# A change to a kernel

A Trainium2 kernel in raw Bass. Each change is traced through the code before it is run; then its result is given, and at the end why.

## The inputs

From the reference program:

~~~python
kernel_name = 'mk_flamingo_gated_d1_seqx_r8_32e749'
~~~

The reference program's inputs, by name, type and shape:

~~~text
x: float32 [16, 256, 128]
ctx_1024: float32 [16, 64, 128]
mask_1x1xSxS2_ik0: int32 [1, 1, 256, 64]
g_xattn: float32 [1]
g_ffn: float32 [1]
L0_xattn_wq: float32 [128, 128]
L0_xattn_bq: float32 [128]
L0_xattn_wk: float32 [128, 128]
L0_xattn_bk: float32 [128]
L0_xattn_wv: float32 [128, 128]
L0_xattn_bv: float32 [128]
L0_xattn_wo: float32 [128, 128]
L0_xattn_bo: float32 [128]
L0_ffn_router_w: float32 [128, 8]
L0_ffn_router_b: float32 [8]
L0_ffn_w1: float32 [8, 128, 1024]
L0_ffn_b1: float32 [8, 1024]
L0_ffn_w2: float32 [8, 512, 128]
L0_ffn_b2: float32 [8, 128]
~~~

## The kernel

This version passes the check below. Parts that the changes do not touch are left out, as marked.

~~~python
from contextlib import ExitStack
import concourse.bass as bass
from concourse import mybir
ALU = mybir.AluOpType
ACT = mybir.ActivationFunctionType
AX = mybir.AxisListType
F32 = mybir.dt.float32
F32R = mybir.dt.float32r
BF16 = mybir.dt.bfloat16
I32 = mybir.dt.int32
P = 128
MASKED = -(2.0 ** 100)
def need(eng, sem, value):
    if isinstance(value, int) and value <= 0:
        return
    eng.wait_ge(sem, value)
def gated_xattn_moe(nc, x, ctx_in, mask, g_xattn, g_ffn, wq, bq, wk, bk, wv, bv, wo, bo,
                    router_w, router_b, w1, b1, w2, b2, out):
    B, S, D = x.shape
    C = ctx_in.shape[1]
    H = 16
    DK = D // H
    E = router_w.shape[1]
    F2 = w1.shape[2]
    F = F2 // 2
    FB = F // P
    TB = S // P
    T = B * TB
    N = B * S
    G = 4
    HG = H // G
    SLOT = P // G
    H2 = H // 2
    PAIRS = H // 2
# ... lines 35 to 37 left out
    CT = T // CH
    FP = B // 2
    ROW = 2 * D + 8
    REGION = N + P
    FT = T + E - 1
    SPARE = FT - T
# ... lines 44 to 59 stand in the diff
            return stack.enter_context(nc.sbuf_tensor("sb_" + name, shape, dt))
        def sem(name):
            return stack.enter_context(nc.semaphore(name))
        ident = sb("ident", [P, P])
        identb = sb("identb", [P, P], BF16)
        before = sb("before", [P, P], BF16)
        ones_b = sb("ones_b", [P, P], BF16)
# ... lines 67 to 73 stand in the diff
        region0 = sb("region0", [P, E])
        region_int = sb("region_int", [P, E], I32)
        region_first = sb("region_first", [P, E])
        minus_half = sb("minus_half", [P, CT])
        pad_rows = sb("pad_rows", [P, ROW])
        w_q = sb("w_q", [P, D])
# ... lines 80 to 82 left out
        w_o = sb("w_o", [P, D])
        w_r = sb("w_r", [P, E])
        b_q = sb("b_q", [P, 1])
        b_k = sb("b_k", [P, 1])
        b_v = sb("b_v", [P, 1])
        b_vb = sb("b_vb", [P, P])
        b_o = sb("b_o", [P, D])
        bo_g = sb("bo_g", [P, D])
        b_r = sb("b_r", [P, E])
        gates = sb("gates", [P, 2])
# ... lines 93 to 95 left out
        b2_g = sb("b2_g", [P, E, D])
        b1_in_rows = sb("b1_in_rows", [E * F2 // P, P])
        b1T = sb("b1T", [P, E, F2 // P])
        xr = sb("xr", [P, T, ROW])
        ctx_sb = sb("ctx_sb", [P, B // 2, D])
        early = sb("early", [P, 4096])
        k4 = sb("k4", [P, B, HG, C])
        k8 = sb("k8", [P, B, H2, C], BF16)
        v_st = sb("v_st", [P, B, G, 64])
# ... lines 105 to 113 stand in the diff
        nmr1 = sb("nmr1", [P, T])
        neg1 = sb("neg1", [P, CT])
        ve1 = sb("ve1", [P, CT])
# ... lines 117 to 124 stand in the diff
        hold = sb("hold", [1, 1])
        st2 = sb("st2", [P, TB, 6])
# ... lines 127 to 148 left out
        r_sum = sb("r_sum", [1, FT])
        tile_expert = sb("tile_expert", [1, FT], I32)
# ... lines 151 to 157 stand in the diff
        fr = early[:, 2048:2048 + NR * ROW].rearrange("p (k r) -> p k r", k=NR)
        pT_flat = pT[:, :, :, :].rearrange("p q a s -> p q (a s)")
        pT_all = pT[:, :, :, :].rearrange("p q a s -> p (q a s)")
        kT = pT_all[:, 0:B * C].rearrange("p (b c) -> p b c", c=C)
        tile_i = pT_all[0:1, 1536:1536 + FT * E].bitcast(I32).rearrange("p (t e) -> p t e", e=E)
        steps_i = oT[0:1, 0:E * T].bitcast(I32).rearrange("p (e t) -> p e t", t=T)
# ... lines 164 to 170 stand in the diff
        fxT = h2T[:, :, 0:P]
        sig, hid = pT_flat[:, 0:2, :], pT_flat[:, 2:4, :]
# ... lines 173 to 175 left out
        psA = bank("A", 2)
        psB = [bank(f"B{g}") for g in range(G)]
# ... lines 178 to 197 stand in the diff
        a_psum, a_max, shift_hi, shift_ready, shift_psum, sm_ready = (
            sem(n) for n in ("a_psum", "a_max", "shift_hi", "shift_ready", "shift_psum", "sm_ready"))
        b_psum, p_ready, pv_done, inv_ready, o_ready = (
            sem(n) for n in ("b_psum", "p_ready", "pv_done", "inv_ready", "o_ready"))
        wo_psum, xb_ready, x2_ready, st2_done, mv2_ready, rstd2_ready, h_ready = (
            sem(n) for n in ("wo_psum", "xb_ready", "x2_ready", "st2_done", "mv2_ready", "rstd2_ready", "h_ready"))
        sigmoid_set = sem("sigmoid_set")
        t2_psum, t2_evac, lg_psum, lg_ready = (sem(n) for n in ("t2_psum", "t2_evac", "lg_psum", "lg_ready"))
        route_dve, onehot_ready, rank_psum, rank_read, region_ready, pos_ready, scattered = (
            sem(n) for n in ("route_dve", "onehot_ready", "rank_psum", "rank_read", "region_ready", "pos_ready", "scattered"))
        table_dve, table_ready, pad_ready, padded = (
# ... lines 209 to 220 left out
        FIRST, LAST = -2, B + 3
# ... lines 222 to 225 left out
        def has(b):
            return 0 <= b < B
        block = stack.enter_context(nc.Block())
        @block.sync
        def _(sp):
            sp.dma_start(ctx_sb[:, :, :], ctx_in.rearrange("(a b) k d -> (b k) a d", b=2)).then_inc(ctx_sem, 16)
            sp.dma_start(w_k[:, :], wk).then_inc(wk_sem, 16)
            xv = x.rearrange("b (t p) d -> p (b t) d", p=P)
            for c in range(CH):
# ... lines 235 to 240 stand in the diff
                             w1.rearrange("e d f -> d e f")[:, i * n:(i + 1) * n, :]).then_inc(w_big, 16)
                sp.dma_start(w_2[:, i * n:(i + 1) * n, :, :],
                             w2.rearrange("e (k p) d -> p e k d", p=P)[:, i * n:(i + 1) * n, :, :])\
                    .then_inc(w_big, 16)
            sp.wait_ge(const_pool, CONSTANTS)
# ... lines 246 to 256 stand in the diff
            def fetch(u, k):
                need(sp, stored[k], 16 * u)
                r = sp.value_load(tile_row[0:1, bass.ds(NR * u + k, 1)], min_val=0, max_val=ROWS - P)
                sp.dma_start(fr[:, k, :], routed[bass.ds(r, P), :]).then_inc(row_in[k], 16)
# ... lines 261 to 263 left out
        def _(pool):
# ... lines 265 to 286 left out
            def rstd(c):
                t0, t1 = c * CT, (c + 1) * CT
                pool.wait_ge(stats_done, 2 * CT * (c + 1))
                need(pool, rstd_ready, 2 * c)
                pool.tensor_scalar(neg1[:, :], mv1[:, t0:t1, 0], -1.0, None, ALU.mult).then_inc(rstd_step, 1)
                pool.tensor_scalar(ve1[:, :], mv1[:, t0:t1, 1], EPS, None, ALU.add).then_inc(rstd_step, 1)
                pool.wait_ge(rstd_step, 2 * c + 2)
# ... lines 294 to 314 stand in the diff
                b = t // TB
                pool.wait_ge(pos_ready, routed_by[b] + 1)
                pool.wait_ge(h_ready, t + 1)
                pool.wait_ge(const_pool, CONSTANTS)
                pool.indirect_dma_start(
                    routed[:, :], bass.IndirectOffsetOnAxis(ap=pos[:, t:t + 1], axis=0),
                    xr[:, t, :], None, bounds_check=ROWS - 1, oob_is_err=True).then_inc(scattered, 16)
            def rstd_2(b):
                par = b % 2
                pool.wait_ge(mv2_ready, TB * (b + 1))
                need(pool, h_ready, TB * (b - 1))
                need(pool, rstd2_ready, 2 * b)
                pool.tensor_scalar(neg2[:, :], mv2[:, par, :, 0], -1.0, None, ALU.mult).then_inc(rstd2_step, 1)
                pool.tensor_scalar(ve2[:, :], mv2[:, par, :, 1], EPS, None, ALU.add).then_inc(rstd2_step, 1)
                pool.wait_ge(rstd2_step, 2 * b + 2)
                pool.tensor_tensor(rstd2[:, par, :], ve2[:, :], minus_half[:, 0:TB], ALU.pow).then_inc(rstd2_ready, 1)
# ... lines 331 to 349 stand in the diff
                    pool.tensor_scalar(b2_g[:, :, :].rearrange("p e d -> p (e d)"),
                                       b2_g[:, :, :].rearrange("p e d -> p (e d)"), tanh_g[:, 1:2], None, ALU.mult)\
                        .then_inc(b2_ready, 1)
            while sent < T:
                scatter(sent)
                sent += 1
# ... lines 356 to 378 left out
        def _(act):
            act.dma_start(mask_i[:, :, :], mask.rearrange("a b (t p) c -> p (a b t) c", p=P)).then_inc(mask_sem, 16)
# ... lines 381 to 395 stand in the diff
                for half in range(2):
                    r0 = C * half
                    act.activation(v_st[r0:r0 + C, 4 * c:4 * c + 4, :, 16:48]
                                   .rearrange("p b g (k h d) -> p (b g) k h d", h=2, d=DK)[:, :, :, half, :],
                                   psB[c][r0:r0 + C, :].rearrange("p (n k h d) -> p n k h d", k=2, h=2, d=DK)
                                   [:, :, :, half, :], ACT.Copy).then_inc(v_ready, 1)
            def normalize(j):
                act.wait_ge(rstd_ready, 2 * (j // 2) + 2)
                need(act, t_psum, j - 1)
                for k in range(1, 4, 2):
                    t = 4 * j + k
                    act.activation(xh[:, j % 2, k, :], xr[:, t, 0:D], ACT.Identity, bias=nmr1[:, t:t + 1],
                                   scale=rstd1[:, t:t + 1]).then_inc(xh_act, 1)
            def turn_out(j):
                act.wait_ge(t_psum, j + 1)
# ... lines 411 to 429 stand in the diff
                    keys8(j + 1)
                if j >= 2 and j < 6:
                    values_in(j - 2)
# ... lines 433 to 439 stand in the diff
                for g in range(G):
                    act.wait_ge(b_psum, G * i + g + 1)
                    act.activation(pT[:, g, :, :].rearrange("p a s -> p (a s)"), psB[g][:, :], ACT.Exp, scale=SCALE)\
                        .then_inc(p_ready, 1)
            def norm2(b):
                par = b % 2
                act.wait_ge(rstd2_ready, 2 * b + 2)
                for k in range(TB):
                    t = TB * b + k
                    act.activation(xr[:, t, D:2 * D], xr[:, t, 0:D], ACT.Identity, bias=nmr2[:, par, k:k + 1],
                                   scale=rstd2[:, par, k:k + 1]).then_inc(h_ready, 1)
            def logits_out(b):
                act.wait_ge(lg_psum, b + 1)
                act.activation(lg_raw[:, TB * b:TB * (b + 1), :].rearrange("p t e -> p (t e)"), psB[0][:, 0:TB * E], ACT.Copy)\
                    .then_inc(lg_ready, 1)
            def turn2_out(b):
                act.wait_ge(t2_psum, b + 1)
                need(act, lg_psum, b - 1)
                act.activation(h2T[:, b % 2, :], psB[1][:, 0:S], ACT.Copy).then_inc(t2_evac, 1)
# ... lines 459 to 484 stand in the diff
                need(act, a_psum2, t - 1)
                act.activation(fxT[:, k, :], psB[2 + k][:, 0:P], ACT.Copy).then_inc(fx_ready, 1)
            def gates_of(t):
# ... lines 488 to 490 left out
                for f in range(FB):
                    act.activation(sig[:, k, f * P:(f + 1) * P], gate_bank(k)[:, f * P:(f + 1) * P], ACT.Sigmoid,
                                   bias=b1T[:, bass.ds(e, 1), FB + f:FB + f + 1].rearrange("p o f -> p (o f)"))\
# ... lines 494 to 502 left out
        def _(dve):
# ... lines 504 to 506 left out
            for k in range(2):
                for half in range(2):
                    c0 = 32 - 16 * k + DK * half
                    dve.memset(v_one[C * half:C * half + C, c0:c0 + DK], 1.0).then_inc(v_zero, 1)
            dve.wait_ge(const_pool, IDENT)
            dve.tensor_copy(identb[:, :], ident[:, :]).then_inc(const_dve, 1)
            dve.tensor_reduce(head_of_row[:, :], ident[:, :].rearrange("p (h d) -> p h d", d=DK), AX.X, ALU.add)\
                .then_inc(const_dve, 1)
            dve.wait_ge(const_dve, 2)
            dve.tensor_reduce(head4[:, :], head_of_row[:, :].rearrange("p (g h) -> p h g", h=HG), AX.X, ALU.add)\
# ... lines 517 to 535 stand in the diff
                for k in range(CT):
                    dve.bn_stats(stats[:, k, :], xr[:, c * CT + k, 0:D]).then_inc(stats_done, 1)
                dve.wait_ge(stats_done, 2 * CT * c + CT)
# ... lines 539 to 597 stand in the diff
            queries(7)
            dve.wait_ge(const_pool, CONSTANTS)
            dve.tensor_copy(rev_expert[:, :], rev_int[:, :]).then_inc(const_dve, 1)
            dve.tensor_copy(region0[:, :], region_int[:, :]).then_inc(const_dve, 1)
# ... lines 602 to 608 stand in the diff
                dve.reciprocal(inv[:, :], psO[:, S:2 * S]).then_inc(inv_ready, 1)
                dve.wait_ge(inv_ready, b + 1)
                need(dve, wo_psum, b)
                dve.tensor_tensor(oT[:, :], psO[:, 0:S], inv[:, :], ALU.mult).then_inc(o_ready, 1)
# ... lines 613 to 623 left out
            def statistics2(b):
                dve.wait_ge(x2_ready, b + 1)
                for k in range(TB):
                    dve.bn_stats(st2[:, k, :], xr[:, TB * b + k, 0:D]).then_inc(st2_done, 1)
            def moments2(b):
                dve.wait_ge(st2_done, TB * (b + 1))
                need(dve, rstd2_ready, 2 * (b - 1))
                for k in range(TB):
                    dve.bn_aggr(mv2[:, b % 2, k, :], st2[:, k, :]).then_inc(mv2_ready, 1)
# ... lines 633 to 643 stand in the diff
                t0, t1 = b0 * TB, b_end * TB
                nt = t1 - t0
                r = 7 * n
                dve.wait_ge(lg_ready, b_end)
                dve.tensor_tensor(lg[:, 0:nt, :], lg_raw[:, t0:t1, :], b_r[:, None, :].to_broadcast([P, nt, E]), ALU.add)\
                    .then_inc(route_dve, 1)
                dve.wait_ge(route_dve, r + 1)
                dve.tensor_reduce(lmax[:, 0:nt], lg[:, 0:nt, :], AX.X, ALU.max).then_inc(route_dve, 1)
# ... lines 652 to 662 left out
            def place(n):
# ... lines 664 to 676 left out
                with nc.allow_low_precision(reason="row numbers: integers below 2**24"):
                    dve.tensor_reduce(pos[:, t0:t1], slot1[:, 0:nt, :], AX.X, ALU.add).then_inc(pos_ready, 1)
            for i in range(FIRST, LAST + 2):
                if has(i - 1):
                    invert(i - 1)
                if has(i + 1):
                    maximum(i + 1, 0)
# ... lines 684 to 696 stand in the diff
                for n, (b0, b_end) in enumerate(GROUPS):
                    if choose_at[n] == i:
                        choose(n)
            dve.wait_ge(region_ready, len(GROUPS))
# ... lines 701 to 754 left out
        def _(pe):
            pe.wait_ge(const_pool, IDENT)
            pe.wait_ge(ctx_sem, 16)
            for c in range(2):
                for k in range(4):
                    last = pe.transpose((psO, psY)[c][:, k * P:(k + 1) * P], ctx_sb[:, 4 * c + k, :], ident[:, :])
# ... lines 761 to 783 stand in the diff
                last.then_inc(t_psum, 1)
            def project(j):
                pe.wait_ge(t_evac, j + 1)
                need(pe, q_ready, j - 1)
                pe.matmul(psA[:, (j % 2) * 512:(j % 2 + 1) * 512], w_q[:, :], turned[:, j % 2, :], start=True, stop=True)\
                    .then_inc(q_psum, 1)
            def project_values(c):
# ... lines 791 to 797 stand in the diff
            pe.wait_ge(k_evac, 1)
            for j in range(FP):
                turn_in(j)
                if j >= 1:
# ... lines 802 to 808 stand in the diff
                    pe.transpose(psB[0][:, 0:E * F2 // P], b1_in_rows[:, :], ident[0:E * F2 // P, 0:E * F2 // P])
                    pe.matmul(psB[0][:, P:2 * P], b_vb[:, :], w_o[:, :], start=True, stop=True).then_inc(bo_psum, 1)
            project(FP - 1)
            def maxima(b, t):
                need(pe, a_max, TB * b + t)
                pe.wait_ge(qm_ready, b // 2 + 1)
                for hf in range(2):
                    r = slice(C * hf, C * hf + C)
                    pe.matmul(psA[:, hf * 512:(hf + 1) * 512], qm[r, b, t * P:(t + 1) * P],
                              k8[r, b, :, :].rearrange("p h k -> p (h k)"), start=True, stop=False,
                              tile_position=(C * hf, 0))
                for hf in range(2):
                    r = slice(C * hf, C * hf + C)
                    last = pe.matmul(psA[:, hf * 512:(hf + 1) * 512], maskT[r, t * P:(t + 1) * P],
                                     identb[r, None, C * hf:C * hf + C].to_broadcast([C, H2, C]), start=False, stop=True,
                                     tile_position=(C * hf, 0))
                last.then_inc(a_psum, 1)
            def scores(b):
# ... lines 827 to 834 left out
                for k in range(2):
                    for g in (3, 0, 2, 1):
                        r = slice(SLOT * g, SLOT * g + SLOT)
                        pe.matmul(psB[g][:, k * S:(k + 1) * S], k4[r, b, 2 * k:2 * k + 2, :].rearrange("p h k -> p (h k)"),
# ... lines 839 to 850 stand in the diff
                for k in range(2):
                    for g in range(G):
                        c0 = 32 - 32 * k
                        kept = (v_st[:, b, g, c0:c0 + 32], v_one[:, c0:c0 + 32])[c]
                        last = pe.matmul(psO[SLOT * g:SLOT * g + SLOT, c * S:(c + 1) * S], kept, pT[:, g, k, :],
                                         start=(k == 0), stop=(k == 1), tile_position=(0, SLOT * g))
                return last
            def output(b):
                pe.wait_ge(o_ready, b + 1)
                need(pe, sm_ready, min(b + 2, B))
                for t in range(TB):
                    last = pe.matmul(psY[:, t * D:(t + 1) * D], oT[:, t * P:(t + 1) * P], w_o[:, :], start=True, stop=True)
# ... lines 863 to 875 stand in the diff
                last.then_inc(lg_psum, 1)
            def ranks(n):
                b0, b_end = GROUPS[n]
                t0, t1 = b0 * TB, b_end * TB
# ... lines 880 to 886 stand in the diff
                    w = nt - k
                    last = pe.matmul(psB[2][:, (k + 1) * E:(nt + 1) * E], ones_b[:, :],
                                     onehot[:, t0 + k:t0 + k + 1, :].to_broadcast([P, w, E]), start=False, stop=(k == nt - 1),
                                     skip_group_check=True)
                last.then_inc(rank_psum, 1)
            def shifts(b):
# ... lines 893 to 915 stand in the diff
                    if place_at[n] == i:
# ... lines 917 to 930 stand in the diff
            pe.wait_ge(table_ready, 2)
            pe.wait_ge(w_big, W_BIG)
            def turn(t):
# ... lines 934 to 936 left out
                pe.transpose(psB[2 + k][:, 0:P], fr[:, j, D:2 * D], ident[:, :]).then_inc(fx_psum, 1)
            def up(t):
# ... lines 939 to 942 left out
                for c, done in ((1, g_psum), (0, a_psum2)):
                    for f in range(FB):
                        o = c * F + f * P
                        last = pe.matmul((up_bank, gate_bank)[c](k)[:, f * P:(f + 1) * P], w_1s[:, k, o:o + P], fxT[:, k, :], start=True, stop=True)
                    last.then_inc(done, 1)
            def down(t):
# ... lines 949 to 951 left out
                for f in range(FB):
                    pe.wait_ge(hid_ready, FB * t + f + 1)
                    last = pe.matmul((psO, psY)[k][:, 0:D], hid[:, k, f * P:(f + 1) * P],
# ... lines 955 to 984 left out
~~~

## The check

Each version is built for the chip and then run in the instruction-level simulator with its race detector on. The run must end, and the outputs must be finite and agree with the reference within bounds. A version can fail by a data race, a semaphore race, a deadlock, NaN or inf, wrong values, a read of memory that it has not written, or a refusal by the build. The simulator fills memory that was never written with NaN and refuses most reads of bytes that still belong to an earlier tile.

## Change 1, to the kernel above

~~~diff
--- before.py
+++ after.py
@@ -44,16 +44,17 @@
     ROWS = E * REGION + SPARE * P
     NO_TOKEN = 2 * N
     GT = 4 * TB
-    GROUPS = [(0, 3), (3, 6), (6, 9), (9, 11), (11, 12), (12, 13), (13, 15), (15, 16)]
+    GROUPS = [(0, 3), (3, 6), (6, 9), (9, 11), (11, 12), (12, 14), (14, 15), (15, 16)]
     routed_by = {}
     for n, (b0, b1_) in enumerate(GROUPS):
         for b in range(b0, b1_):
             routed_by[b] = n
-    LATE = B - 2
+    LATE = B - 3
     logits_at = {b: b + (3 if b < LATE else 2) for b in range(B)}
     choose_at = [logits_at[b_end - 1] for b0, b_end in GROUPS]
     place_at = [n + 1 for n in choose_at]
     routed = nc.dram_tensor("routed_rows", (ROWS, ROW), F32, kind="Internal").ap()
+    pad_block = routed[E * REGION:E * REGION + P, :].rearrange("(a b) r -> a (b r)", a=16)
     out_rows = out.rearrange("b s d -> (b s) d")
     with ExitStack() as stack:
         def sb(name, shape, dt=F32):
@@ -67,7 +68,10 @@
         head_of_row = sb("head_of_row", [P, H])
         head4 = sb("head4", [P, HG])
         head8 = sb("head8", [P, H2])
-        head_cols = sb("head_cols", [C + 32, PAIRS, P], BF16)
+        of_slot = sb("of_slot", [P, SLOT])
+        of_head = sb("of_head", [P, HG])
+        shift_cols = sb("shift_cols", [P, 2, P], BF16)
+        key_cols = sb("key_cols", [P, P], BF16)
         v_one = sb("v_one", [P, 2 * 32])
         rev_expert = sb("rev_expert", [P, E])
         rev_int = sb("rev_int", [P, E], I32)
@@ -105,9 +109,6 @@
         mask_i = sb("mask_i", [P, TB, C], I32)
         mask_b = sb("mask_b", [P, TB, 2, C], BF16)
         maskT = sb("maskT", [P, S], BF16)
-        seen = sb("seen", [P, TB, C])
-        some = sb("some", [P, TB])
-        some_b = sb("some_b", [P, TB], BF16)
         stats = sb("stats", [P, CT, 6])
         mv1 = sb("mv1", [P, T, 2])
         rstd1 = sb("rstd1", [P, T])
@@ -117,8 +118,8 @@
         qT = sb("qT", [P, B, S])
         qm = sb("qm", [P, B, S], BF16)
         top = sb("top", [P, 2, TB, H])
-        shift = sb("shift", [P, TB, 2, H], BF16)
-        sm = sb("sm", [C + 32, 2, S], BF16)
+        shift = sb("shift", [P, TB, P], BF16)
+        sm = sb("sm", [P, 2, S], BF16)
         pT = sb("pT", [P, G, 2, S])
         inv = sb("inv", [P, S])
         oT = sb("oT", [P, S])
@@ -151,7 +152,7 @@
         tile_row = sb("tile_row", [1, FT], I32)
         pad_i = sb("pad_i", [1, E], I32)
         NR = 6
-        ctxT = early[:, 0:2048].rearrange("p (b a c) -> p b a c", b=B, a=2)
+        ctxT = early[:, 0:2048].rearrange("p (b r c) -> p b r c", b=B, r=2)
         xh = early[:, 2048:3072].rearrange("p (j t d) -> p j t d", j=2, d=D)
         turned = early[:, 3072:4096].rearrange("p (j s) -> p j s", j=2)
         w_1s = early[:, 0:2 * F2].rearrange("p (k f) -> p k f", k=2)
@@ -164,7 +165,6 @@
         ctx_flat = ctx_sb[:, :, :].rearrange("p a d -> p (a d)")
         steps_f = ctx_flat[0:1, 0:E * T].rearrange("p (e t) -> p e t", t=T)
         tile_f = ctx_flat[0:1, 256:256 + FT * E].rearrange("p (t e) -> p t e", e=E)
-        q_keep = inv[:, :]
         over = early[0:1, 0:E * T].rearrange("p (e t) -> p e t", t=T)
         past = early[0:1, 256:256 + FT * E].rearrange("p (t e) -> p t e", e=E)
         jumps = early[0:1, 768:768 + FT * E].rearrange("p (t e) -> p t e", e=E)
@@ -178,20 +178,22 @@
         psO = bank("O")
         psY = bank("Y")
         psO16 = psO[:, :].bitcast(BF16)
+        shift_parts = shift[:, :, :].rearrange("p t (g x) -> p t g x", g=G)
+        tops = top[:, :, :, :].rearrange("p a t (g h) -> p a t g h", g=G)
         psY16 = psY[:, :].bitcast(BF16)
         ctx_sem, mask_sem, wk_sem, wv_sem, wqk_sem, w_in, w_big = (
             sem(n) for n in ("ctx_sem", "mask_sem", "wk_sem", "wv_sem", "wqk_sem", "w_in", "w_big"))
         x_in = [sem(f"x_in{c}") for c in range(CH)]
         const_pool, const_dve = sem("const_pool"), sem("const_dve")
         pads_in = sem("pads_in")
-        ctx_psum, ctx_evac, mask_dve, mask_psum, mask_evac = (
-            sem(n) for n in ("ctx_psum", "ctx_evac", "mask_dve", "mask_psum", "mask_evac"))
+        ctx_psum, ctx_evac, ctx_evac1, shift_zero, mask_dve, mask_psum, mask_evac = (
+            sem(n) for n in ("ctx_psum", "ctx_evac", "ctx_evac1", "shift_zero", "mask_dve", "mask_psum", "mask_evac"))
         k_psum, k_evac, k4_ready, k8_ready = (
             sem(n) for n in ("k_psum", "k_evac", "k4_ready", "k8_ready"))
         v_psum, v_ready, v_zero, wv_swapped = sem("v_psum"), sem("v_ready"), sem("v_zero"), sem("wv_swapped")
         tanh_done, bv_ready, bo_psum, bo_sum, bo_ready, b1_turned, b1_ready, b2_ready = (
             sem(n) for n in ("tanh_done", "bv_ready", "bo_psum", "bo_sum", "bo_ready", "b1_turned", "b1_ready", "b2_ready"))
-        stats_done, rstd_ready, xh_pool, xh_act = (sem(n) for n in ("stats_done", "rstd_ready", "xh_pool", "xh_act"))
+        stats_done, rstd_ready, xh_dve, xh_act = (sem(n) for n in ("stats_done", "rstd_ready", "xh_dve", "xh_act"))
         rstd_step, rstd2_step = sem("rstd_step"), sem("rstd2_step")
         t_psum, t_evac, q_psum, q_ready, qm_ready = (
             sem(n) for n in ("t_psum", "t_evac", "q_psum", "q_ready", "qm_ready"))
@@ -235,6 +237,15 @@
                 sp.dma_start(xr[:, c * CT:(c + 1) * CT, 0:D], xv[:, c * CT:(c + 1) * CT, :]).then_inc(x_in[c], 16)
                 if c == 0:
                     sp.dma_start(w_v[:, :], wv).then_inc(wv_sem, 16)
+            sp.dma_start(gates[:, 0:1], g_xattn.rearrange("(o n) -> o n", o=1).to_broadcast([P, 1])).then_inc(w_in, 16)
+            sp.dma_start(gates[:, 1:2], g_ffn.rearrange("(o n) -> o n", o=1).to_broadcast([P, 1])).then_inc(w_in, 16)
+            sp.dma_start(b_v[:, :], bv.rearrange("(d o) -> d o", o=1)).then_inc(w_in, 16)
+            sp.dma_start(b_o[:, :], bo.rearrange("(o n) -> o n", o=1).to_broadcast([P, D])).then_inc(w_in, 16)
+            sp.dma_start(w_o[:, :], wo).then_inc(w_in, 16)
+            sp.dma_start(w_r[:, :], router_w).then_inc(w_in, 16)
+            sp.dma_start(b_r[:, :], router_b.rearrange("(o n) -> o n", o=1).to_broadcast([P, E])).then_inc(w_in, 16)
+            sp.dma_start(b1_in_rows[:, :], b1.rearrange("e (k p) -> (e k) p", p=P)).then_inc(w_in, 16)
+            sp.dma_start(b2_g[:, :, :], b2.rearrange("(o e) d -> o e d", o=1).to_broadcast([P, E, D])).then_inc(w_big, 16)
             for i in range(W_PARTS):
                 n = E // W_PARTS
                 sp.dma_start(w_1[:, i * n:(i + 1) * n, :],
@@ -246,11 +257,11 @@
             for k in range(SPARE):
                 r0 = E * REGION + k * P
                 sp.dma_start(routed[r0:r0 + P, :], pad_rows[:, :]).then_inc(pads_in, 16)
+            sp.wait_ge(pads_in, 16 * SPARE)
             sp.wait_ge(pad_ready, 1)
             for e in range(E // 2):
                 r = sp.value_load(pad_i[0:1, e:e + 1], min_val=0, max_val=ROWS - P)
-                sp.dma_start(routed[bass.ds(r, P), :], pad_rows[:, :]).then_inc(padded, 16)
-            sp.wait_ge(pads_in, 16 * SPARE)
+                sp.dma_start(routed[bass.ds(r, P), :].rearrange("(a b) r -> a (b r)", a=16), pad_block).then_inc(padded, 16)
             sp.wait_ge(scattered, 16 * T)
             sp.wait_ge(padded, 16 * E)
             sp.wait_ge(table_ready, 2)
@@ -294,21 +305,11 @@
                 pool.tensor_tensor(rstd1[:, t0:t1], ve1[:, :], minus_half[:, :], ALU.pow).then_inc(rstd_ready, 1)
                 pool.wait_ge(rstd_ready, 2 * c + 1)
                 pool.tensor_tensor(nmr1[:, t0:t1], neg1[:, :], rstd1[:, t0:t1], ALU.mult).then_inc(rstd_ready, 1)
-            def normalize(j):
-                need(pool, t_psum, j - 1)
-                for k in range(0, 4, 2):
-                    t = 4 * j + k
-                    pool.tensor_scalar(xh[:, j % 2, k, :], xr[:, t, 0:D], mv1[:, t, 0:1], rstd1[:, t:t + 1],
-                                       ALU.subtract, ALU.mult).then_inc(xh_pool, 1)
             for c in range(CH):
                 rstd(c)
-                normalize(2 * c)
-                normalize(2 * c + 1)
             def add_bias(b):
                 pool.wait_ge(bo_ready, 1)
                 need(pool, t_psum, b // 2 + 1)
-                need(pool, xh_act, 2 * (b // 2 + 1))
-                pool.wait_ge(xh_pool, 2 * (b // 2 + 1))
                 pool.tensor_tensor(xr[:, b * TB:(b + 1) * TB, 0:D], xr[:, b * TB:(b + 1) * TB, 0:D],
                                    bo_g[:, None, :].to_broadcast([P, TB, D]), ALU.add).then_inc(xb_ready, 1)
             def scatter(t):
@@ -331,19 +332,20 @@
                 pool.wait_ge(rstd2_ready, 2 * b + 1)
                 pool.tensor_tensor(nmr2[:, par, :], neg2[:, :], rstd2[:, par, :], ALU.mult).then_inc(rstd2_ready, 1)
             ready, sent = 0, 0
-            for i in range(FIRST, LAST):
-                if has(i):
-                    add_bias(i)
-                room = 3 if i <= B else 2
-                while sent < ready and room:
-                    scatter(sent)
-                    sent += 1
-                    room -= 1
+            add_bias(0)
+            for i in range(1, LAST):
                 if has(i - 1):
                     rstd_2(i - 1)
                 for n, (b0, b_end) in enumerate(GROUPS):
                     if place_at[n] == i:
                         ready = b_end * TB
+                room = 3 if i < B else T
+                while sent < ready and room:
+                    scatter(sent)
+                    sent += 1
+                    room -= 1
+                if has(i):
+                    add_bias(i)
                 if i == 2:
                     pool.wait_ge(w_big, W_BIG)
                     pool.wait_ge(tanh_done, 1)
@@ -381,15 +383,6 @@
             act.dma_start(b_k[:, :], bk.rearrange("(d o) -> d o", o=1)).then_inc(wk_sem, 16)
             act.dma_start(w_q[:, :], wq).then_inc(wqk_sem, 16)
             act.dma_start(b_q[:, :], bq.rearrange("(d o) -> d o", o=1)).then_inc(wqk_sem, 16)
-            act.dma_start(gates[:, 0:1], g_xattn.rearrange("(o n) -> o n", o=1).to_broadcast([P, 1])).then_inc(w_in, 16)
-            act.dma_start(gates[:, 1:2], g_ffn.rearrange("(o n) -> o n", o=1).to_broadcast([P, 1])).then_inc(w_in, 16)
-            act.dma_start(b_v[:, :], bv.rearrange("(d o) -> d o", o=1)).then_inc(w_in, 16)
-            act.dma_start(b_o[:, :], bo.rearrange("(o n) -> o n", o=1).to_broadcast([P, D])).then_inc(w_in, 16)
-            act.dma_start(w_o[:, :], wo).then_inc(w_in, 16)
-            act.dma_start(w_r[:, :], router_w).then_inc(w_in, 16)
-            act.dma_start(b_r[:, :], router_b.rearrange("(o n) -> o n", o=1).to_broadcast([P, E])).then_inc(w_in, 16)
-            act.dma_start(b1_in_rows[:, :], b1.rearrange("e (k p) -> (e k) p", p=P)).then_inc(w_in, 16)
-            act.dma_start(b2_g[:, :, :], b2.rearrange("(o e) d -> o e d", o=1).to_broadcast([P, E, D])).then_inc(w_big, 16)
             def values_in(c):
                 act.wait_ge(v_psum, c + 1)
                 act.wait_ge(v_zero, 6)
@@ -411,19 +404,28 @@
                 need(act, q_psum, j - 1)
                 act.activation(turned[:, j % 2, :], (psO, psY)[j % 2][:, :], ACT.Copy).then_inc(t_evac, 1)
             def queries(j):
-                act.wait_ge(q_ready, j + 1)
-                act.activation(qm[:, 2 * j:2 * j + 2, :], qT[:, 2 * j:2 * j + 2, :], ACT.Copy).then_inc(qm_ready, 1)
+                act.wait_ge(q_psum, j + 1)
+                act.activation(qT[:, 2 * j:2 * j + 2, :].rearrange("p b s -> p (b s)"),
+                               psA[:, (j % 2) * 512:(j % 2 + 1) * 512], ACT.Identity, bias=b_q[:, 0:1]).then_inc(q_ready, 1)
             def keys8(h):
                 act.wait_ge(k_evac, 1)
                 act.wait_ge(const_dve, 4)
                 act.activation(k8[:, :, h, :], kT[:, :, :], ACT.Copy, scale=head8[:, h:h + 1]).then_inc(k8_ready, 1)
+            act.wait_ge(ctx_psum, 2)
+            act.activation(ctxT[:, 8:16, :, :],
+                           psY[:, :].rearrange("p (b c) -> p b c", b=8)[:, :, None, :].to_broadcast([P, 8, 2, C]), ACT.Copy).then_inc(ctx_evac1, 1)
+            act.wait_ge(wk_sem, 32)
+            act.wait_ge(k_psum, 1)
+            act.activation(kT[:, :, :].rearrange("p b c -> p (b c)"), psA[:, :], ACT.Identity, bias=b_k[:, 0:1])\
+                .then_inc(k_evac, 1)
+            act.wait_ge(wqk_sem, 32)
             keys8(0)
             normalize(0)
             normalize(1)
             for j in range(FP):
                 turn_out(j)
-                if j >= 2:
-                    queries(j - 2)
+                if j >= 1:
+                    queries(j - 1)
                 if j + 2 < FP:
                     normalize(j + 2)
                 if j < 3:
@@ -433,7 +435,6 @@
                 if j == 4:
                     act.wait_ge(w_in, W_IN)
                     act.activation(tanh_g[:, :], gates[:, :], ACT.Tanh).then_inc(tanh_done, 1)
-            queries(FP - 2)
             queries(FP - 1)
             def exps(i):
                 need(act, pv_done, i)
@@ -459,26 +460,27 @@
             def shifts(b):
                 act.wait_ge(shift_psum, b + 1)
                 need(act, b_psum, G * (b - 1))
-                act.activation(sm[C:C + 32, b % 2, :], psY16[0:32, 0:S], ACT.Copy).then_inc(sm_ready, 1)
-            act.wait_ge(mask_evac, 3)
+                act.activation(sm[:, b % 2, :], psY16[:, 0:S], ACT.Copy).then_inc(sm_ready, 1)
             for i in range(FIRST, LAST):
                 if has(i):
                     exps(i)
                 if has(i - 3) and logits_at[i - 3] == i:
                     logits_out(i - 3)
                 if has(i - 2):
-                    norm2(i - 2)
                     turn2_out(i - 2)
                 if has(i - 2) and logits_at[i - 2] == i:
                     logits_out(i - 2)
+                if has(i - 1):
+                    norm2(i - 1)
                 if has(i + 1):
                     shifts(i + 1)
                 if i == B - 1:
                     act.activation(hold[:, :], tanh_g[0:1, 0:1], ACT.Sigmoid).then_inc(sigmoid_set, 1)
+            act.wait_ge(pads_in, 16 * SPARE)
             act.wait_ge(pad_ready, 1)
             for e in range(E // 2, E):
                 r = act.value_load(pad_i[0:1, e:e + 1], min_val=0, max_val=ROWS - P)
-                act.dma_start(routed[bass.ds(r, P), :], pad_rows[:, :]).then_inc(padded, 16)
+                act.dma_start(routed[bass.ds(r, P), :].rearrange("(a b) r -> a (b r)", a=16), pad_block).then_inc(padded, 16)
             def rows(t):
                 k = t % 2
                 act.wait_ge(fx_psum, t + 1)
@@ -517,19 +519,21 @@
                 .then_inc(const_dve, 1)
             dve.tensor_reduce(head8[:, :], head_of_row[:, :].rearrange("p (s h) -> p h s", h=H2), AX.X, ALU.add)\
                 .then_inc(const_dve, 1)
-            for c in range(2):
-                dve.wait_ge(ctx_psum, c + 1)
-                dve.tensor_copy(ctxT[:, 8 * c:8 * c + 8, :, :],
-                                (psO, psY)[c][:, :].rearrange("p (b k) -> p b k", k=C)[:, :, None, :]
-                                .to_broadcast([P, 8, 2, C])).then_inc(ctx_evac, 1)
+            dve.tensor_reduce(of_slot[:, :], ident[:, :].rearrange("p (g x) -> p x g", g=G), AX.X, ALU.add).then_inc(const_dve, 1)
+            dve.wait_ge(ctx_psum, 1)
+            dve.tensor_copy(ctxT[:, 0:8, :, :],
+                            psO[:, :].rearrange("p (b c) -> p b c", b=8)[:, :, None, :].to_broadcast([P, 8, 2, C])).then_inc(ctx_evac, 1)
+            dve.tensor_tensor(key_cols[:, :].rearrange("p (a c) -> p a c", c=C), ident[:, None, 0:C].to_broadcast([P, 2, C]),
+                              ident[:, None, C:P].to_broadcast([P, 2, C]), ALU.add).then_inc(const_dve, 1)
+            dve.wait_ge(const_dve, 5)
+            dve.tensor_tensor(of_head[:, :], of_slot[:, 0:HG], of_slot[:, HG:2 * HG], ALU.add).then_inc(const_dve, 1)
             dve.wait_ge(mask_sem, 16)
             dve.tensor_scalar(mask_b[:, :, :, :], mask_i[:, :, None, :].to_broadcast([P, TB, 2, C]), 0.0, MASKED,
                               ALU.is_equal, ALU.mult).then_inc(mask_dve, 1)
-            dve.tensor_scalar(seen[:, :, :], mask_i[:, :, :], 0.0, None, ALU.not_equal).then_inc(mask_dve, 1)
-            dve.wait_ge(mask_dve, 2)
-            dve.tensor_reduce(some[:, :], seen[:, :, :], AX.X, ALU.max).then_inc(mask_dve, 1)
-            dve.wait_ge(mask_dve, 3)
-            dve.tensor_copy(some_b[:, :], some[:, :]).then_inc(mask_dve, 1)
+            dve.memset(shift[:, :, :], 0.0).then_inc(shift_zero, 1)
+            dve.wait_ge(const_dve, 7)
+            dve.tensor_copy(shift_cols[:, :, :].rearrange("p k (a c) -> p (k a) c", c=C),
+                            of_head[:, :, None].to_broadcast([P, HG, C])).then_inc(const_dve, 1)
             def statistics(c):
                 dve.wait_ge(x_in[c], 16)
                 need(dve, stats_done, 2 * CT * c)
@@ -539,59 +543,60 @@
                 for k in range(CT):
                     dve.bn_aggr(mv1[:, c * CT + k, :], stats[:, k, :]).then_inc(stats_done, 1)
             def queries(j):
-                dve.wait_ge(q_psum, j + 1)
-                dve.scalar_tensor_tensor(out=qT[:, 2 * j:2 * j + 2, :],
-                                         in0=psA[:, (j % 2) * 512:(j % 2 + 1) * 512].rearrange("p (b s) -> p b s", s=S),
-                                         scalar=b_q[:, 0:1], in1=q_keep[:, None, :].to_broadcast([P, 2, S]),
-                                         op0=ALU.add, op1=ALU.mult).then_inc(q_ready, 1)
+                dve.wait_ge(q_ready, j + 1)
+                dve.tensor_copy(qm[:, 2 * j:2 * j + 2, :], qT[:, 2 * j:2 * j + 2, :]).then_inc(qm_ready, 1)
+            def normalize(j):
+                dve.wait_ge(rstd_ready, 2 * (j // 2) + 1)
+                need(dve, t_psum, j - 1)
+                for k in range(0, 4, 2):
+                    t = 4 * j + k
+                    dve.tensor_scalar(xh[:, j % 2, k, :], xr[:, t, 0:D], mv1[:, t, 0:1], rstd1[:, t:t + 1],
+                                      ALU.subtract, ALU.mult).then_inc(xh_dve, 1)
+            def keys4(h):
+                dve.tensor_scalar(k4[:, :, h, :], kT[:, :, :], head4[:, h:h + 1], None, ALU.mult).then_inc(k4_ready, 1)
+            def keys8(h):
+                dve.tensor_scalar(k8[:, :, h, :], kT[:, :, :], head8[:, h:h + 1], None, ALU.mult).then_inc(k8_ready, 1)
             statistics(0)
-            dve.wait_ge(wk_sem, 32)
-            dve.wait_ge(k_psum, 1)
-            dve.tensor_scalar(kT[:, :, :].rearrange("p b k -> p (b k)"), psA[:, :], b_k[:, 0:1], None, ALU.add)\
-                .then_inc(k_evac, 1)
-            dve.wait_ge(mask_psum, 1)
-            dve.tensor_copy(maskT[:, :], psO16[:, 0:S]).then_inc(mask_evac, 1)
-            for par in range(2):
-                dve.tensor_copy(sm[0:C, par, :], psO16[0:C, 0:S]).then_inc(mask_evac, 1)
-            dve.tensor_copy(q_keep[:, :], psO[:, S:2 * S]).then_inc(mask_evac, 1)
-            statistics(1)
             dve.wait_ge(wv_sem, 16)
             for k in range(2):
                 dve.tensor_copy(w_vp[:, :].rearrange("p (g k r) -> p g k r", k=2, r=16)[:, :, k, :],
                                 w_v[:, :].rearrange("p (g k r) -> p g k r", k=2, r=16)[:, :, 1 - k, :])\
                     .then_inc(wv_swapped, 1)
-            dve.wait_ge(wqk_sem, 32)
-            dve.wait_ge(mask_evac, 4)
+            dve.wait_ge(mask_psum, 1)
+            dve.tensor_copy(maskT[:, :], psO16[:, 0:S]).then_inc(mask_evac, 1)
+            statistics(1)
             dve.wait_ge(k_evac, 1)
-            for h in range(2):
-                dve.tensor_scalar(k4[:, :, h, :], kT[:, :, :], head4[:, h:h + 1], None, ALU.mult).then_inc(k4_ready, 1)
+            keys4(0)
+            normalize(0)
+            keys4(1)
+            normalize(1)
+            statistics(2)
             queries(0)
-            statistics(2)
+            normalize(2)
+            keys4(2)
             queries(1)
-            for h in range(2, HG):
-                dve.tensor_scalar(k4[:, :, h, :], kT[:, :, :], head4[:, h:h + 1], None, ALU.mult).then_inc(k4_ready, 1)
+            normalize(3)
+            statistics(3)
             queries(2)
-            statistics(3)
+            normalize(4)
+            keys4(3)
+            keys8(4)
+            queries(3)
+            normalize(5)
+            keys8(5)
+            keys8(6)
+            queries(4)
+            normalize(6)
+            keys8(7)
+            queries(5)
+            normalize(7)
             dve.wait_ge(w_in, W_IN)
             dve.tensor_copy(b_vb[:, :], b_v[:, 0:1].to_broadcast([P, P])).then_inc(bv_ready, 1)
-            queries(3)
-            for h in range(4, 6):
-                dve.tensor_scalar(k8[:, :, h, :], kT[:, :, :], head8[:, h:h + 1], None, ALU.mult).then_inc(k8_ready, 1)
-            queries(4)
-            for h in range(6, H2):
-                dve.tensor_scalar(k8[:, :, h, :], kT[:, :, :], head8[:, h:h + 1], None, ALU.mult).then_inc(k8_ready, 1)
-            queries(5)
-            dve.tensor_copy(head_cols[0:C, :, :].rearrange("p q (a c) -> p (q a) c", c=C),
-                            ident[0:C, None, 0:C].to_broadcast([C, H, C])).then_inc(const_dve, 1)
-            dve.tensor_tensor(head_cols[C:C + 32, :, :].rearrange("p q (a c) -> p (q a) c", c=C),
-                              ident[C:C + 32, C:C + H, None].to_broadcast([32, H, C]),
-                              ident[C:C + 32, C + H:C + 2 * H, None].to_broadcast([32, H, C]), ALU.add)\
-                .then_inc(const_dve, 1)
+            queries(6)
             dve.wait_ge(bo_psum, 1)
             dve.tensor_tensor(bo_g[:, :], psB[0][:, P:2 * P], b_o[:, :], ALU.add).then_inc(bo_sum, 1)
             dve.tensor_copy(b1T[:, :, :].rearrange("p e k -> p (e k)"), psB[0][:, 0:E * F2 // P])\
                 .then_inc(b1_ready, 1)
-            queries(6)
             dve.wait_ge(bo_sum, 1)
             dve.wait_ge(tanh_done, 1)
             dve.tensor_scalar(bo_g[:, :], bo_g[:, :], tanh_g[:, 0:1], None, ALU.mult).then_inc(bo_ready, 1)
@@ -602,7 +607,7 @@
             dve.tensor_copy(region_first[:, :], region_int[:, :]).then_inc(const_dve, 1)
             dve.tensor_copy(steps_f[:, :, :], steps_i[:, :, :]).then_inc(const_dve, 1)
             dve.tensor_copy(tile_f[:, :, :], tile_i[:, :, :]).then_inc(const_dve, 1)
-            dve.wait_ge(const_dve, 11)
+            dve.wait_ge(const_dve, 13)
             def invert(b):
                 dve.wait_ge(pv_done, b + 1)
                 need(dve, o_ready, b)
@@ -633,11 +638,14 @@
             def shift_high(b):
                 dve.wait_ge(a_max, TB * (b + 1))
                 need(dve, shift_psum, b)
-                dve.tensor_scalar(shift[:, :, 0, :], top[:, b % 2, :, :], -1.0, None, ALU.mult).then_inc(shift_hi, 1)
+                if b == 0:
+                    dve.wait_ge(shift_zero, 1)
+                dve.tensor_scalar(shift_parts[:, :, :, 0:HG], tops[:, b % 2, :, :, :], -1.0, None, ALU.mult)\
+                    .then_inc(shift_hi, 1)
             def shift_low(b):
                 dve.wait_ge(shift_hi, b + 1)
-                dve.scalar_tensor_tensor(out=shift[:, :, 1, :], in0=top[:, b % 2, :, :], scalar=-1.0,
-                                         in1=shift[:, :, 0, :], op0=ALU.mult, op1=ALU.subtract)\
+                dve.scalar_tensor_tensor(out=shift_parts[:, :, :, HG:2 * HG], in0=tops[:, b % 2, :, :, :], scalar=-1.0,
+                                         in1=shift_parts[:, :, :, 0:HG], op0=ALU.mult, op1=ALU.subtract)\
                     .then_inc(shift_ready, 1)
             def choose(n):
                 b0, b_end = GROUPS[n]
@@ -684,13 +692,12 @@
                 if has(i - 1):
                     add_residual(i - 1)
                     statistics2(i - 1)
+                    moments2(i - 1)
                 for n, (b0, b_end) in enumerate(GROUPS):
                     if place_at[n] == i:
                         place(n)
                 if has(i + 1):
                     maximum(i + 1, 1)
-                if has(i - 1):
-                    moments2(i - 1)
                 if has(i + 1):
                     shift_high(i + 1)
                     shift_low(i + 1)
@@ -761,23 +768,21 @@
                 last.then_inc(ctx_psum, 1)
             pe.wait_ge(wk_sem, 32)
             for c in range(2):
-                pe.wait_ge(ctx_evac, c + 1)
+                pe.wait_ge((ctx_evac, ctx_evac1)[c], 1)
                 last = pe.matmul(psA[:, c * 512:(c + 1) * 512], w_k[:, :], ctxT[:, 8 * c:8 * c + 8, 0, :],
                                  start=True, stop=True)
             last.then_inc(k_psum, 1)
-            pe.wait_ge(mask_dve, 4)
+            pe.wait_ge(mask_dve, 1)
             pe.wait_ge(const_dve, 1)
             for t in range(TB):
-                pe.transpose(psO16[:, t * P:(t + 1) * P], mask_b[:, t, :, :].rearrange("p a k -> p (a k)"), identb[:, :])
-            for t in range(TB):
-                last = pe.matmul(psO[:, S + t * P:S + (t + 1) * P], some_b[:, t:t + 1].to_broadcast([P, P]), identb[:, :],
-                                 start=True, stop=True)
+                last = pe.transpose(psO16[:, t * P:(t + 1) * P], mask_b[:, t, :, :].rearrange("p a k -> p (a k)"),
+                                    identb[:, :])
             last.then_inc(mask_psum, 1)
             def turn_in(j):
                 if j == 0:
-                    pe.wait_ge(mask_evac, 4)
+                    pe.wait_ge(mask_evac, 1)
                 need(pe, t_evac, j - 1)
-                pe.wait_ge(xh_pool, 2 * (j + 1))
+                pe.wait_ge(xh_dve, 2 * (j + 1))
                 pe.wait_ge(xh_act, 2 * (j + 1))
                 for k in range(4):
                     last = pe.transpose((psO, psY)[j % 2][:, k * P:(k + 1) * P], xh[:, j % 2, k, :], ident[:, :])
@@ -791,7 +796,7 @@
                 if c == 0:
                     pe.wait_ge(wv_swapped, 2)
                 for k in range(4):
-                    last = pe.matmul(psB[c][:, k * D:(k + 1) * D], ctxT[:, 4 * c + k, :, :].rearrange("p a k -> p (a k)"),
+                    last = pe.matmul(psB[c][:, k * D:(k + 1) * D], ctxT[:, 4 * c + k, :, :].rearrange("p r c -> p (r c)"),
                                      w_vp[:, :], start=True, stop=True)
                 last.then_inc(v_psum, 1)
             pe.wait_ge(wqk_sem, 32)
@@ -802,7 +807,7 @@
                     project(j - 1)
                 if 1 <= j < 5:
                     project_values(j - 1)
-                if j == 5:
+                if j == FP - 1:
                     pe.wait_ge(w_in, W_IN)
                     pe.wait_ge(v_ready, 2)
                     pe.wait_ge(bv_ready, 1)
@@ -839,12 +844,20 @@
                                   qT[r, b, :], start=(k == 0), stop=False, tile_position=(SLOT * g, 0),
                                   skip_group_check=True)
             def masks(b):
+                for k in range(2):
+                    for g in range(G):
+                        r = slice(C * (g % 2), C * (g % 2) + C)
+                        pe.matmul(psB[g][:, k * S:(k + 1) * S], key_cols[r, :], maskT[r, :], start=False, stop=False,
+                                  tile_position=(C * (g % 2), 0), skip_group_check=True)
+            def subtract_maxima(b):
                 pe.wait_ge(sm_ready, b + 1)
-                for g in range(G):
-                    for k in range(2):
-                        last = pe.matmul(psB[g][:, k * S:(k + 1) * S], head_cols[:, 2 * g + k, :], sm[:, b % 2, :],
-                                         start=False, stop=(k == 1), skip_group_check=True)
-                    last.then_inc(b_psum, 1)
+                for k in range(2):
+                    for g in range(G):
+                        r = slice(SLOT * g, SLOT * g + SLOT)
+                        last = pe.matmul(psB[g][:, k * S:(k + 1) * S], shift_cols[r, k, :], sm[r, b % 2, :], start=False,
+                                         stop=(k == 1), tile_position=(SLOT * g, 0), skip_group_check=True)
+                        if k == 1:
+                            last.then_inc(b_psum, 1)
             def values(b, c):
                 pe.wait_ge(p_ready, G * (b + 1))
                 need(pe, o_ready, b)
@@ -863,13 +876,13 @@
                 last.then_inc(wo_psum, 1)
             def turn2(b):
                 pe.wait_ge(h_ready, TB * (b + 1))
-                need(pe, p_ready, min(G * (b + 3), G * B))
+                need(pe, p_ready, min(G * (b + 2) + 2, G * B))
                 for k in range(TB):
                     last = pe.transpose(psB[1][:, k * P:(k + 1) * P], xr[:, TB * b + k, D:2 * D], ident[:, :])
                 last.then_inc(t2_psum, 1)
             def logits(b):
                 pe.wait_ge(t2_evac, b + 1)
-                need(pe, p_ready, min(G * (b + 4), G * B))
+                need(pe, p_ready, min(G * (b + 3) + 1, G * B))
                 for k in range(TB):
                     last = pe.matmul(psB[0][:, k * E:(k + 1) * E], h2T[:, b % 2, k * P:(k + 1) * P], w_r[:, :],
                                      start=True, stop=True)
@@ -880,7 +893,7 @@
                 nt = t1 - t0
                 pe.wait_ge(onehot_ready, n + 1)
                 need(pe, region_ready, n)
-                need(pe, p_ready, min(G * (place_at[n] + 1), G * B))
+                need(pe, p_ready, min(G * place_at[n] + 3, G * B))
                 pe.matmul(psB[2][:, 0:nt * E], before[:, :], onehot[:, t0:t1, :], start=True, stop=False,
                           skip_group_check=True)
                 for k in range(nt):
@@ -893,23 +906,24 @@
                 pe.wait_ge(shift_ready, b + 1)
                 need(pe, x2_ready, b - 1)
                 for t in range(TB):
-                    last = pe.transpose(psY16[0:32, t * P:(t + 1) * P], shift[:, t, :, :].rearrange("p a h -> p (a h)"),
-                                        identb[:, :])
+                    last = pe.transpose(psY16[:, t * P:(t + 1) * P], shift[:, t, :], identb[:, :])
                 last.then_inc(shift_psum, 1)
-            pe.wait_ge(mask_evac, 4)
+            pe.wait_ge(mask_evac, 1)
             pe.wait_ge(k4_ready, HG)
             pe.wait_ge(k8_ready, H2)
-            pe.wait_ge(const_dve, 11)
+            pe.wait_ge(const_dve, 13)
             pe.wait_ge(const_pool, CONSTANTS)
             pe.wait_ge(q_ready, FP)
             pe.wait_ge(t_evac, FP)
             for i in range(FIRST, LAST + 2):
                 if has(i):
-                    masks(i)
+                    subtract_maxima(i)
                 if has(i - 1):
                     output(i - 1)
                 if has(i - 3) and logits_at[i - 3] == i:
                     logits(i - 3)
+                if has(i - 2):
+                    turn2(i - 2)
                 if has(i + 1):
                     maxima(i + 1, 1)
                 for n, (b0, b_end) in enumerate(GROUPS):
@@ -917,14 +931,12 @@
                         ranks(n)
                 if has(i):
                     values(i, 1)
-                if has(i - 2):
-                    turn2(i - 2)
-                if has(i):
                     values(i, 0).then_inc(pv_done, 1)
                 if has(i - 2) and logits_at[i - 2] == i:
                     logits(i - 2)
                 if has(i + 1):
                     scores(i + 1)
+                    masks(i + 1)
                     shifts(i + 1)
                 if has(i + 2):
                     maxima(i + 2, 0)
~~~

### Trace

1. Hunks in diff order.
- GROUPS and LATE change; `pad_block` is a new DRAM view.
- `head_cols` is replaced by `of_slot`, `of_head`, `shift_cols`, `key_cols`; `seen`, `some`, `some_b`, `q_keep` go.
- `shift` and `sm` become 128 wide or high; `shift_parts` and `tops` are new views.
- New semaphores `ctx_evac1`, `shift_zero`, `xh_dve`.
- Weight DMAs move from ACT to SP; pad copies become DRAM to DRAM.
- Pool loses normalize and its loop is reordered.
- ACT takes half of ctxT, kT and qT; DVE takes normalize, qm and constants.
- `norm2`, `turn2` and `moments2` move, and `p_ready` thresholds shrink.
- PE splits masks from `subtract_maxima`.

2. Constants. `const_dve` is incremented by identb 1, head_of_row 2, head4 3, head8 4, of_slot 5, key_cols 6, of_head 7, shift_cols 8, then five copies: 13. The waits `const_dve, 5` before of_head, 7 before shift_cols and 13 at the end agree. Each wait names its producer, as the Trainium skill's Vector page demands for a same-engine read after write.

3. Do the new tables mean the right thing? `of_slot[p,x]` is 1 where p%32==x, so `of_head[p,h]` is 1 for p%32 in {h, 4+h}. `shift_parts` puts the high part at 32g+0..3 and the low part at 32g+4..7. After the transpose, row 32g+x of `sm` matches. `shift_cols[r,k,:]` selects heads 2k and 2k+1 of slot g, the pair that `k4[r, b, 2*k:2*k+2]` holds. `key_cols[p]` is 1 at columns p%64, and `maskT` holds the mask in both halves. The values agree.

4. Are unwritten bytes of `shift` transposed? All 128 columns are read, but `dve.memset(shift...)` covers them and `shift_high(0)` waits `shift_zero`. The other columns stay 0.

5. Was `q_keep` needed for rows with every key masked? Formerly mask and maximum cancelled in one matmul, leaving the score. Now the score is first absorbed: s + (-2^100) rounds to -2^100 in fp32. The maximum is also -2^100, its bf16 high part is exact and its low part 0. The result is 0 for each key, hence uniform weights, as zero queries gave. Partly masked rows get exp of a huge negative number, 0.

6. PSUM groups. Scores use start only at k=0, which clears the bank's bits; k=1 columns then overwrite; masks and maxima add. Row tiles: scores(g=1) uses rows 32-63 and mask(g=1) rows 64-127, both into psB[1]. Can they overlap? The Trainium skill's PSUM page says different row tiles must not write one bank at once. Scores end with g=1 (rows 32-63), and mask g=0 occupies rows 0-63, so it follows it in the same rows; mask g=1 starts after mask g=0 starts. Scores g=2 precedes mask g=1, which shares rows 64-95, and mask g=2 comes later. What closes it is that scores (K = 32) and masks (K = 64) are in different tiling modes: the page's measured collision is between row tiles of one tiling mode. `subtract_maxima` comes after full-array transposes and maxima.

7. `b_psum` is incremented at k=1 for g=0..3, so exps waiting G*i+g+1 match; k=0 was earlier, and the TensorE page states matmuls complete in program order. `sm` parity reuse waits `b_psum` 4(b-1), which covers b-2.

8. Thresholds. turn2(i-2) waits 4i+2, so bank B1 was read by exps(i). logits(i-3) waits 4i+1, bank B0 read. ranks waits 4i+3, bank B2 read. Late logits at i=b+2: b=13 gives min(65,64)=64, met by exps(15) at i=15. Could an earlier b ask for exps(i+1)? LATE=13, so no. Groups choose at 5,8,11,13,14,15,16,17 and place at 6,9,12,14,15,16,17,18. At i=15 logits(12), turn2(13), logits(13) run in that order; logits(13) waits `t2_evac` 14, after logits_out(12) on ACT. The last scores, 15, is issued at i=14, before any altered group.

9. Loop cycles. ACT i: exps(i), turn2_out(i-2), norm2(i-1), shifts(i+1). norm2(i-1) needs Pool rstd_2(i-1), DVE moments2(i-1), PE output(i-1), all in iteration i and before anything needing shifts(i+1). turn2(i-2) needs `h_ready` from ACT i-1. Pool scatters after rstd_2(i-1), and place(n) needs exps(i), ranks and add_bias(i-1). No cycle.

10. Prologue. DVE normalize(0), normalize(1) precede queries(0), which needs ACT queries(0) at j=1, project(0), turn_in(1) with `xh_dve` 4: met. At j=2, `xh_dve` 6 comes after queries(0): met. ACT normalize(4) needs rstd_ready 6, from statistics(2), issued before queries(0). ACT normalize(6) at j=4 needs statistics(3), issued before queries(2), which needs only turn_in(3), `xh_dve` 8: met. At j=7 PE needs `bv_ready`, set before queries(6). k4 reaches 4; k8 gets 4 from ACT and 4 from DVE.

11. Removed waits. add_bias drops `xh_act` and `xh_pool`, but `t_psum` b//2+1 follows PE waits on both. PE mask transposes into psO follow `ctx_evac`; turn_in(1) into psY follows `ctx_evac1`. maxima into psA follow `q_ready` 8, and `qm_ready` orders qm. DVE's old wait on ctx_psum 2, needed for `tile_f` over ctx_sb, is covered by `k_evac`.

12. Pads. `pad_block` is the first spare block, and both queues wait `pads_in` 16*SPARE before reading it. Both views are [16, 8*264]. A destination ends within its region since REGION = N + P, so it does not touch the spare block. `padded` still totals 16*E; W_IN and W_BIG counts are unchanged by the move.

13. Space: `head_cols` (2048 B) goes; shift_cols, key_cols and the larger `shift` add about 1.2 KiB, so no growth. The new DVE operands have three free dimensions at most, and PSUM is read by DVE or ACT only.

14. Hidden lines of `scores` hold the waits on `t2_evac` and `lg_ready`; they are left out and unchanged. The riskiest new access is the mask accumulation into psB from other row tiles, closed by the different tiling modes in step 6. No fault is found; a pass is the forecast.

Verdict before the run: it passes the check (chance of passing: 80 in 100).

### Result

The version passed the check. It also gave the right result on a Trainium2 chip.

## Why change 1 passed

A near version deadlocked:

~~~text
DeadlockException: Deadlock detected!
simulate(): machine quiescent with 12 timeline(s) still parked — deadlock:
  Core 0: DVE waits for ACT, ACT waits for PE, PE waits for DVE.
  Core 0: DVE is stuck at I-4300 (TensorCopy, kernel.py:547): q_ready (Sem146) is 5 and must be >= 6. ACT I-2090 (Activation, kernel.py:408) would add 1, but comes 2 instructions after I-2087, where ACT is stuck; 2 more instructions would add to it.
  Core 0: ACT is stuck at I-2087 (EventSemaphore, just before kernel.py:405): t_psum (Sem143) is 6 and must be >= 7. PE I-7494 (Matmult, kernel.py:788) would add 1, but comes 6 instructions after I-7486, where PE is stuck; 1 more instruction would add to it.
[cut]
~~~

From that version to this one:

~~~diff
--- before.py
+++ after.py
@@ -808,5 +808,5 @@
                 if 1 <= j < 5:
                     project_values(j - 1)
-                if j == 5:
+                if j == FP - 1:
                     pe.wait_ge(w_in, W_IN)
                     pe.wait_ge(v_ready, 2)
~~~

The version holds because the PE block that waits on `bv_ready` stands under `if j == FP - 1:`, with FP = 8. DVE sets `bv_ready` only after `queries(5)` and `normalize(7)`. DVE `queries(5)` waits for `q_ready` 6. ACT adds that in its own `queries(5)`, at j = 6, after `turn_out(6)`, which waits for `t_psum` 7, so PE must first issue `turn_in(6)`. With the block at j = 7, PE has issued `turn_in(6)`, `project(5)`, `turn_in(7)` and `project(6)` before it waits. DVE therefore gets past `queries(5)`, and `normalize(7)` supplies `xh_dve` 16 before `bv_ready`.

The near version had `if j == 5:`. PE entered the block with `t_psum` at 6. The message shows ACT needing 7 and DVE stuck with `q_ready` 5 where 6 is needed, and PE stuck 6 instructions before the transpose that would add to `t_psum`. The printed part does not name PE's semaphore, but it says that PE waits for DVE. In the block only `bv_ready` comes from DVE, which sets it just past its stuck point; the `xh_dve` 14 that `turn_in(6)` needs was already supplied by `normalize(6)`. The rule comes from the code and the message: each engine's stream stops at its own wait, so an increment placed behind a wait must not be needed for that wait.

The trace in hindsight. The forecast was right. Step 10 decided it, but thinly: "At j=7 PE needs `bv_ready`, set before queries(6)" is true, yet it does not follow `queries(5)`, the wait ahead of that increment and the one that closed the near version's cycle. Recounts agree: `const_dve` reaches 13, the choose and place lists hold, and 4·(13+3)+1 = 65 is cut to 64. Step 14's account of the left-out waits in `scores` is a guess. Step 14 named the mask accumulation from other row tiles as the riskiest place and rested on step 6; the pass and the right result on a chip show no fault there. The pass also settles the doubts about loop order, thresholds and pads for this input; whether the input has a fully masked row is not shown, so step 5 rests on its own arithmetic.

To carry over. When work in a software-pipelined prologue moves between engines, take each cross-engine wait and list every wait that stands before its increment on the producing engine; check that the waiting engine has already issued what those waits need.
